# A change to a kernel

A Trainium2 kernel in Tile. Each change is traced through the code before it is run; then its result is given, and at the end why.

## The inputs

From the reference program:

~~~python
kernel_name = 'mk_gnn_resnorm_d1_gnn_r8_db2771'
_drawn_inputs = setup_inputs
def setup_inputs(seed: int=0):
    np.random.seed(seed)
    _w = jnp.asarray
    def _rec_inputs():
        import jax
        import jax.numpy as jnp
        _gk = jax.random.key(seed)
        x = -0.000202 + 1 * jax.random.normal(jax.random.fold_in(_gk, 1), (6250, 128), jnp.float32)
        _s = jax.random.randint(jax.random.fold_in(_gk, 2), (100000,), 0, 6250, jnp.int32)
        _d = jax.random.randint(jax.random.fold_in(_gk, 3), (100000,), 0, 6250, jnp.int32)
        _loop = jnp.arange(6250, dtype=jnp.int32)
        src = jnp.concatenate([_s, _d, _loop])
        dst = jnp.concatenate([_d, _s, _loop])
        _o = jnp.argsort(dst, stable=True)
        src = src[_o]
        dst = dst[_o]
        edge_attr_128 = -6.47781e-05 + 0.999943 * jax.random.normal(jax.random.fold_in(_gk, 11), (206250, 128), jnp.float32)
        return (x, src, dst, edge_attr_128)
    x, src, dst, edge_attr_128 = _rec_inputs()
    def _L0_gnn_setup():
        import jax, jax.numpy as jnp
        import numpy as np
        N_NODES = 6250
        N_EDGES = 200000
        DIM_H = 128
        N_HEADS = 8
        OUT_DIM = DIM_H // N_HEADS
        key = jax.random.key(seed)
        ks = jax.random.split(key, 7)
        scale = 1.0 / np.sqrt(DIM_H)
        return {'h': jax.random.normal(ks[0], (N_NODES, DIM_H), dtype=jnp.float32), 'edge_attr': jax.random.normal(ks[1], (N_EDGES, DIM_H), dtype=jnp.float32), 'WQ': jax.random.normal(ks[2], (DIM_H, DIM_H), dtype=jnp.float32) * scale, 'WK': jax.random.normal(ks[3], (DIM_H, DIM_H), dtype=jnp.float32) * scale, 'WV': jax.random.normal(ks[4], (DIM_H, DIM_H), dtype=jnp.float32) * scale, 'WE': jax.random.normal(ks[5], (DIM_H, DIM_H), dtype=jnp.float32) * scale, 'edge_index': jax.random.randint(ks[6], (2, N_EDGES), 0, N_NODES, dtype=jnp.int64)}
    _L0_gnn_all = _L0_gnn_setup()
    _L0_gnn_in = {k: v for k, v in _L0_gnn_all.items() if k in ('WQ', 'WK', 'WV', 'WE')}
    del _L0_gnn_all
    return {'x': x, 'src': src, 'dst': dst, 'edge_attr_128': edge_attr_128, 'L0_gnn_WQ': _L0_gnn_in['WQ'], 'L0_gnn_WK': _L0_gnn_in['WK'], 'L0_gnn_WV': _L0_gnn_in['WV'], 'L0_gnn_WE': _L0_gnn_in['WE']}
def setup_inputs(seed=0):
    import zlib
    import numpy as np
    out = dict(_drawn_inputs(seed))
    spreads = {}
    factors = {}
    for name, (base, spread) in spreads.items():
        noise = np.random.default_rng([zlib.crc32(name.encode()), seed]).standard_normal(out[name].shape)
        drawn = base * np.exp(spread * noise) if base else spread * noise
        out[name] = jnp.asarray(drawn.astype(out[name].dtype))
    for name, factor in factors.items():
        out[name] = (out[name] * factor).astype(out[name].dtype)
    return out
~~~

## The kernel

This version passes the check below.

~~~python
from contextlib import ExitStack
import concourse.bass as bass
import concourse.tile as tile
from concourse import mybir
from concourse.bass import ds
from concourse._compat import with_exitstack
F32 = mybir.dt.float32
I32 = mybir.dt.int32
BF16 = mybir.dt.bfloat16
U8 = mybir.dt.uint8
AF = mybir.ActivationFunctionType
ALU = mybir.AluOpType
AX = mybir.AxisListType
P = 128
N, E, D, H, DH = 6250, 206250, 128, 8, 16
NT = (E + P - 1) // P
EPAD = NT * P
B = 4
G = 4
HW = 64
HALF = 16
DRIFT = 24
LEFT, RIGHT = 43, 128
XC = LEFT + N + RIGHT
MW = D + H
CH = 8
GB = 14
XB = 12
LOCK = XB + 6
STEP = 3
GLEAD = 2
OHB = (3, 5)
TAIL = 8
LAST = NT - TAIL
QL = N // P
HEAD = 132
NG = (NT + G - 1) // G
AHEAD = 2
EB = 6
SLAG = 2
WT = 8
RC = 16
NJ = (NT + WT - 1) // WT
QW = 42
QP = 3
QROWS = QP * QW
QLOOK = 3
QREG = 16
COL0 = 32
COLP = (13, 5)
COLA = (8, 13)
COLV = (8, 3)
COLL = 8
RING = 4096
SUMS = 8
XT_AT = RING + P
NB = (N + P - 1) // P
def cut_batches():
    out, t = [], 0
    while t < NT:
        k = B
        if t >= NT - TAIL:
            k = 2 if NT - t > 3 else 1
        out.append(range(t, t + k))
        t += k
    return out
def column_tiles():
    batches = cut_batches()
    at = (COL0 + k * COLP[0] // COLP[1] for k in range(len(batches)))
    return [batches[b][-1] for b in at if b < len(batches) and batches[b][-1] < NT - TAIL - 4 * B]
def pair_of(t):
    return (t // (2 * G), t // G % 2) if t < LAST else (NT, 1)
def pair_start(k):
    return (2 * k * G * N + NT // 2) // NT - DRIFT
def window_start(t):
    k, half = pair_of(t)
    return QL * P + HW if k == NT else pair_start(k) + HALF * half
def q_built(j):
    return min(NB, (j * N // NJ + 3 * P - 1) // P)
@with_exitstack
def edge_attention(ctx: ExitStack, tc: tile.TileContext, x, xT, srcT, srcC, dstT, dstB, dst0, bnd, lo, eaT,
                   wq, wkv, we, out, kv, qtab, qs, relD):
    nc = tc.nc
    cp = ctx.enter_context(tc.tile_pool(name="const", bufs=1))
    xT_sb = cp.tile([P, XC], F32, name="xT_sb")
    C0 = min(NT, HEAD)
    src_sb = [cp.tile([P, C0], I32, name="src0"), cp.tile([P, max(1, NT - C0)], I32, name="src1")]
    nc.sync.dma_start(src_sb[0], srcT[:, :C0])
    wkv_sb = cp.tile([D, 2 * D], F32, name="wkv_sb")
    nc.scalar.dma_start(wkv_sb, wkv)
    NX = 6
    cuts = [XC * i // NX for i in range(NX + 1)]
    for a, b in zip(cuts, cuts[1:]):
        nc.sync.dma_start(xT_sb[:, a:b], xT[:, a:b])
    wq_sb = cp.tile([D, D], F32, name="wq_sb")
    we_sb = cp.tile([D, D], F32, name="we_sb")
    nc.scalar.dma_start(we_sb, we)
    nc.scalar.dma_start(wq_sb, wq)
    dst_sb = cp.tile([P, NT], I32, name="dst_sb")
    rel = dst_sb.bitcast(F32)
    ones = cp.tile([P, 1], F32, name="ones")
    nc.vector.memset(ones, 1.0)
    iota_f = cp.tile([P, P], F32, name="iota_f")
    shift = cp.tile([P, 3 * P], F32, name="shift")
    ident = cp.tile([P, P], F32, name="ident")
    halves = [[cp.tile([P, B, P], F32, name=f"onehot{h}{i}") for i in range(OHB[h])] for h in range(2)]
    cnt_i = cp.tile([1, 1], I32, name="cnt_i")
    batches = cut_batches()
    nbat = len(batches)
    col_batches = [t // B for t in column_tiles()]
    col_half = (len(col_batches) + 1) // 2
    col_at = cp.tile([col_half, 2, P], I32, name="col_at")
    def src_col(t):
        return src_sb[0][:, t:t + 1] if t < C0 else src_sb[1][:, t - C0:t - C0 + 1]
    with ExitStack() as fast:
        ip = fast.enter_context(tc.tile_pool(name="init", bufs=1))
        nc.scalar.dma_start(dst_sb[:, :C0], dstT[:, :C0])
        lo_sb = ip.tile([P, NG], I32, name="lo_sb")
        nc.scalar.dma_start(lo_sb, lo)
        io_i = ip.tile([P, 3 * P], I32, name="io_i")
        nc.gpsimd.iota(io_i, pattern=[[1, 3 * P]], base=-P, channel_multiplier=-1)
        io2 = ip.tile([P, P], I32, name="io2")
        nc.gpsimd.iota(io2, pattern=[[1, P]], base=0, channel_multiplier=0)
        nc.vector.tensor_scalar(shift[:HW], io_i[:HW], 0, None, op0=ALU.is_equal)
        nc.vector.tensor_scalar(shift[HW:], io_i[HW:], HALF - HW, None, op0=ALU.is_equal)
        nc.vector.tensor_scalar(ident, io_i[:, P:2 * P], 0, None, op0=ALU.is_equal)
        for h in range(2):
            for tl in halves[h]:
                nc.vector.memset(tl[:, :, HW - HW * h:P - HW * h], 0.0)
        nc.vector.tensor_copy(iota_f, io2)
        dB_sb = [ip.tile([P, WT * P], I32, name="dB_sb", bufs=1)]
        nc.scalar.dma_start(dB_sb[0][:min(P, NJ)], dstB[:min(P, NJ)])
        bnd_c = ip.tile([P, (NJ + P - 1) // P], I32, name="bnd_c")
        nc.scalar.dma_start(bnd_c, bnd[1:].rearrange("o (g p) -> p (o g)", p=P))
        starts = ip.tile([1, NJ], I32, name="starts")
        nc.scalar.dma_start(starts, dst0)
        bnd_r = ip.tile([1, NJ], I32, name="bnd_r")
        nc.scalar.dma_start(bnd_r, bnd[:1, :NJ])
        nc.vector.tensor_tensor(starts, starts, bnd_r, op=ALU.min)
        nc.vector.tensor_scalar(starts, starts, QP, None, op0=ALU.mult)
        third = ip.tile([P, 1], I32, name="third")
        nc.gpsimd.iota(third, pattern=[[0, 1]], base=0, channel_multiplier=21846)
        nc.vector.tensor_scalar(third, third, 16, None, op0=ALU.arith_shift_right)
        node = ip.tile([P, 1], F32, name="node")
        nc.vector.tensor_copy(node, third)
        cn = ip.tile([P, 16], F32, name="cn")
        nc.vector.memset(cn, 0.0)
        counts = []
        def count(rows, cl, vals, hi):
            nc.vector.tensor_scalar(cl, vals, 0.0, float(hi), op0=ALU.max, op1=ALU.min)
            nc.vector.tensor_tensor(cl, cl, vals, op=ALU.is_equal)
            nc.vector.tensor_reduce(cn[:rows, len(counts):len(counts) + 1], cl, axis=AX.X, op=ALU.add)
            counts.append(rows)
        def from_window(i):
            a, k = i * P, min(P, NJ - i * P)
            if i == len(dB_sb):
                dB_sb.append(ip.tile([P, WT * P], I32, name="dB_sb", bufs=1))
                nc.sync.dma_start(dB_sb[i][:k], dstB[a:a + k])
            d = dB_sb[i]
            w = ip.tile([P, 1], F32, name="wq0", bufs=2)
            nc.vector.tensor_tensor(w[:k], d[:k, :1], bnd_c[:k, i:i + 1], op=ALU.min)
            r = ip.tile([P, WT * P], BF16, name="relq", bufs=1)
            nc.vector.tensor_scalar(r[:k], d[:k], w[:k], None, op0=ALU.subtract)
            nc.sync.dma_start(relD[a:a + k], r[:k])
            cl = wp.tile([P, WT * P], F32, name="clq", tag="kvst", bufs=2)
            count(k, cl[:k], r[:k], QW - 1)
        def relative(a, b):
            while a < b:
                g = a // G
                if a % G or b - a < G:
                    e = min(b, (g + 1) * G)
                    nc.vector.tensor_tensor(rel[:, a:e], dst_sb[:, a:e],
                                            lo_sb[:, g:g + 1].to_broadcast([P, e - a]), op=ALU.subtract)
                else:
                    e = b - (b - a) % G
                    k = (e - a) // G
                    nc.vector.tensor_tensor(
                        rel[:, a:e].rearrange("p (g t) -> p g t", t=G),
                        dst_sb[:, a:e].rearrange("p (g t) -> p g t", t=G),
                        lo_sb[:, g:g + k, None].to_broadcast([P, k, G]), op=ALU.subtract)
                a = e
        relative(0, C0)
        def late_loads():
            if NT > C0:
                nc.sync.dma_start(src_sb[1], srcT[:, C0:])
                nc.sync.dma_start(dst_sb[:, C0:], dstT[:, C0:])
        def count_inside():
            W = 4 * 2 * D
            for a in range(0, NT, W):
                e = min(NT, a + W)
                cl = wp.tile([P, W], F32, name="cl", tag="kvst", bufs=2)[:, :e - a]
                count(P, cl, rel[:, a:e], HW - 1)
            nc.vector.tensor_reduce(cn[:, :1], cn, axis=AX.X, op=ALU.add)
            pc = psT.tile([1, 1], F32, name="pc", tag="oT")
            nc.tensor.matmul(pc, cn[:, :1], ones, start=True, stop=True)
            nc.vector.tensor_copy(cnt_i, pc)
        gp = fast.enter_context(tc.tile_pool(name="gather", bufs=GB))
        ep = fast.enter_context(tc.tile_pool(name="edges", bufs=EB))
        wp = fast.enter_context(tc.tile_pool(name="work", bufs=3))
        sp = fast.enter_context(tc.tile_pool(name="sums", bufs=7))
        psE = fast.enter_context(tc.tile_pool(name="psE", bufs=1, space=bass.MemoryType.PSUM))
        psQ = fast.enter_context(tc.tile_pool(name="psQ", bufs=1, space=bass.MemoryType.PSUM))
        psT = fast.enter_context(tc.tile_pool(name="psT", bufs=2, space=bass.MemoryType.PSUM))
        psA = fast.enter_context(tc.tile_pool(name="psA", bufs=2, space=bass.MemoryType.PSUM))
        psX = fast.enter_context(tc.tile_pool(name="psX", bufs=1, space=bass.MemoryType.PSUM))
        iota_p = psX.tile([P, HW], F32, name="iota_p")
        exp_p = psX.tile([P, B, H], F32, name="exp_p")
        nc.vector.tensor_copy(iota_p, iota_f[:, :HW])
        def pair_bank(i, name, shape):
            pool, tag = ((psE, "eps"), (psT, "oT"), (psQ, "qps"), (psT, "oT"))[i % 4]
            return pool.tile(shape, F32, name=name, tag=tag)
        KB = 4
        def table(b0):
            st = wp.tile([P, KB, 2 * D], F32, name="kvst", bufs=2)
            blocks = range(b0, min(NB, b0 + KB))
            for b in blocks:
                n = min(P, N - b * P)
                ps = pair_bank(b, "kvacc", [P, 2 * D])
                made = nc.tensor.matmul(ps[:n], xT_sb[:, LEFT + b * P:LEFT + b * P + n], wkv_sb,
                                        start=True, stop=True)
                if b % 2:
                    nc.vector.tensor_copy(st[:n, b - b0, :], ps[:n])
                else:
                    nc.scalar.copy(st[:n, b - b0, :], ps[:n])
            full = [b for b in blocks if (b + 1) * P <= N]
            if full:
                nc.sync.dma_start(
                    kv[b0 * P:(b0 + len(full)) * P].rearrange("(b p) f -> p b f", p=P),
                    st[:, :len(full), :])
            if len(full) < len(blocks):
                b = blocks[-1]
                nc.sync.dma_start(kv[b * P:N], st[:N - b * P, b - b0, :])
            return made
        manual = []
        xbs, stores, norms, pending, waiting, ready, finished, loaded_x = {}, [], [], [], [], [], [], set()
        built, qwork, loaded, regs, rels = [], [], {}, [], {}
        def q_rows(q):
            n = min(P, N - q * P)
            ps = psT.tile([P, D], F32, name="qrows", tag="oT")
            nc.tensor.matmul(ps[:n], xT_sb[:, LEFT + q * P:LEFT + q * P + n], wq_sb, start=True, stop=True)
            yield ps
            st = wp.tile([P, QP, D], BF16, name="qst", bufs=2)
            r1 = wp.tile([P, D], F32, name="qr1", bufs=2)
            yield nc.vector.tensor_copy(st[:n, 0, :], ps[:n])
            yield nc.vector.tensor_tensor(r1[:n], ps[:n], st[:n, 0, :], op=ALU.subtract)
            yield nc.vector.tensor_copy(st[:n, 1, :], r1[:n])
            yield nc.vector.tensor_tensor(st[:n, 2, :], r1[:n], st[:n, 1, :], op=ALU.subtract)
            nc.sync.dma_start(qs[q * P * QP:(q * P + n) * QP].rearrange("(p s) f -> p s f", s=QP), st[:n])
            built.append(q)
        def build_q(until, now):
            while qwork or (now and len(built) < until):
                if not qwork:
                    qwork.append(q_rows(len(built)))
                if next(qwork[0], None) is None:
                    qwork.pop()
                if not now:
                    break
        def load_q(j):
            if j >= NJ or j in loaded:
                return
            if j % QREG == 0:
                regs[:] = nc.values_load_multi_w_load_instructions(
                    starts[0:1, j:min(NJ, j + QREG)], engines=(mybir.EngineType.SP,),
                    min_val=0, max_val=(N - QW) * QP,
                    skip_runtime_bounds_check_because="starts are bounded by bnd")[1]
            loaded[j] = wp.tile([QROWS, D], BF16, name="qw", bufs=QLOOK + 2)
            nc.sync.dma_start(loaded[j], qs[ds(regs[j % QREG], QROWS), :])
        def load_rel(c):
            if c in rels or c * RC >= NT:
                return
            n = min(RC, NT - c * RC) * P
            rels[c] = wp.tile([QROWS, RC * P], BF16, name="relb", bufs=2)
            nc.sync.dma_start(rels[c][:, :n], relD.rearrange("j e -> (j e)")[None, c * RC * P:c * RC * P + n]
                              .to_broadcast([QROWS, n]))
        chunks, aggs, sums, st8, expanded = {}, {}, {}, {}, {}
        def load_chunk(c):
            if c in chunks or c * CH >= NT:
                return
            n = min(CH, NT - c * CH) * P
            tl = ep.tile([P, CH * P], F32, name="ea")
            nc.sync.dma_start(tl[:, :n], eaT[:, c * CH * P:c * CH * P + n])
            chunks[c] = tl
        def ea_tiles(t, n):
            load_chunk(t // CH)
            j = t % CH * P
            return chunks[t // CH][:, j:j + n * P]
        def lag(b):
            return max(STEP, 12 - (b - LOCK) // 40)
        col_tiles, xT_bytes = {}, xT_sb.bitcast(U8)
        used = [0, 0]
        copied, projected = {}, []
        def columns(eng, b, share=1.0):
            size, runs = COLA if eng is nc.scalar else COLV
            first = 0 if eng is nc.scalar else COLA[0] * COLA[1]
            engine = mybir.EngineType.Activation if eng is nc.scalar else mybir.EngineType.DVE
            copy = eng.copy if eng is nc.scalar else eng.tensor_copy
            due = int((b - COL0 + COLL - 1 + share) * runs * COLP[1] / COLP[0] + 1e-6)
            while copied.get(engine, 0) < min(due, len(col_batches) * runs):
                k, j = divmod(copied.get(engine, 0), runs)
                copied[engine] = copied.get(engine, 0) + 1
                if k not in col_tiles:
                    col_tiles[k] = wp.tile([P, P], F32, name="xcol", bufs=4)
                to, j = col_tiles[k].bitcast(U8), first + j * size
                at = nc.values_load_multi_w_load_instructions(
                    col_at[k % col_half:k % col_half + 1, k // col_half, j:j + size], engines=(engine,),
                    min_val=XT_AT + 4 * LEFT, max_val=XT_AT + 4 * (LEFT + N - 1),
                    skip_runtime_bounds_check_because="edges name nodes")[1]
                for c in range(size):
                    copy(to[:, 4 * (j + c):4 * (j + c) + 4], xT_bytes[:, ds(at[c] - XT_AT, 4)])
        def project_columns(b):
            if b not in col_batches:
                return
            g = gathered[b]
            k = col_batches.index(b)
            pk = psT.tile([P, 2 * D], F32, name="colkv", tag="oT")
            nc.tensor.matmul(pk, col_tiles.pop(k), wkv_sb, start=True, stop=True)
            projected.append((g, pk))
        def place_columns():
            while projected:
                g, pk = projected.pop()
                nc.vector.tensor_copy(g[:, B - 1, :], pk)
        def gather(b, made=None):
            rows, f = (x, D) if b < XB else (kv, 2 * D)
            g = gp.tile([P, B, 2 * D], F32, name="kvrows")
            for i, t in enumerate(batches[b]):
                if b in col_batches and i == B - 1:
                    continue
                k = min(P, (E - t * P + 63) // 64 * 64)
                if k < P:
                    nc.vector.memset(g[k:, i, :], 0.0)
                ins = nc.gpsimd.indirect_dma_start(
                    out=g[:k, i, :f], out_offset=None, in_=rows,
                    in_offset=bass.IndirectOffsetOnAxis(ap=src_col(t)[:k], axis=0))
                if i == 0 and b >= LOCK:
                    made = expanded[b - lag(b)]
                if i == 0 and made is not None:
                    tc.add_manual_dep(ins.ins, made.ins.name,
                                      mybir.DependencyInfo(mybir.DependencyClass.Sync, mybir.DependencyReason.DATA),
                                      reason="gathers keep to TensorE's pace")
            return g
        def project(g, n):
            pt = psT.tile([P, B, P], F32, name="xtps", tag="oT")
            for i in range(n):
                nc.tensor.transpose(pt[:, i, :], g[:, i, :D], ident)
            xgT = wp.tile([P, B, P], F32, name="xgT", tag="kq", bufs=2)
            nc.scalar.copy(xgT[:, :n], pt[:, :n])
            for i in range(0, n, 2):
                k = min(2, n - i)
                pk = pair_bank(i // 2, "kvps", [P, 2, 2 * D])
                for j in range(k):
                    nc.tensor.matmul(pk[:, j, :], xgT[:, i + j, :], wkv_sb, start=True, stop=True)
                nc.scalar.copy(g[:, i:i + k, :], pk[:, :k, :])
        def stage_0(b):
            t0, n = batches[b][0], len(batches[b])
            half = pair_of(t0)[1]
            oh = halves[half][used[half] % OHB[half]]
            used[half] += 1
            nc.vector.tensor_tensor(oh[:, :n, HW * half:HW * half + HW],
                                    iota_p[:, None, :].to_broadcast([P, n, HW]),
                                    rel[:, t0:t0 + n, None].to_broadcast([P, n, HW]), op=ALU.is_equal)
            st8[b] = oh, None
        def stage_0t(b):
            t0, n = batches[b][0], len(batches[b])
            oh = st8[b][0]
            ohT = wp.tile([QROWS, B * P], BF16, name="onehotT", bufs=AHEAD + 2)
            e0 = t0 % RC * P
            nc.vector.tensor_scalar(ohT[:, :n * P], rels[t0 // RC][:, e0:e0 + n * P], node[:QROWS], None,
                                    op0=ALU.is_equal)
            st8[b] = oh, ohT
        def stage_a(b, g):
            t0, n = batches[b][0], len(batches[b])
            if b < XB:
                project(g, n)
            oh, ohT = st8.pop(b)
            pq = psQ.tile([P, B, D], F32, name="qps")
            for i in range(n):
                expanded[b] = nc.tensor.matmul(pq[:, i, :], ohT[:, i * P:i * P + P], loaded[t0 // WT],
                                               start=True, stop=True)
            pe = psE.tile([P, B, D], F32, name="eps")
            ea = ea_tiles(t0, n)
            for i in range(n):
                nc.tensor.matmul(pe[:, i, :], ea[:, i * P:i * P + P], we_sb, start=True, stop=True)
            st8[b] = [n, g, oh, pq, pe]
        def stage_b(b):
            n, g, oh, pq, pe = st8[b]
            t0 = wp.tile([P, B, D], F32, name="kq", bufs=2)
            nc.vector.tensor_tensor(t0[:, :n], g[:, :n, :D], pq[:, :n], op=ALU.mult)
            yield
            t1 = wp.tile([P, B, D], F32, name="kqe", bufs=2)
            nc.vector.tensor_tensor(t1[:, :n], t0[:, :n], pe[:, :n], op=ALU.mult)
            yield
            sc = wp.tile([P, B, H], F32, name="sc")
            nc.vector.tensor_reduce(sc[:, :n], t1[:, :n].rearrange("p b (h d) -> p b h d", h=H),
                                    axis=AX.X, op=ALU.add)
            yield
            nc.vector.tensor_scalar(sc[:, :n], sc[:, :n], -20.0, 20.0, op0=ALU.max, op1=ALU.min)
            st8[b] = [n, g, oh, sc]
        def weigh(b):
            n, g, oh, sc = st8[b]
            nc.scalar.activation(exp_p[:, :n], sc[:, :n], AF.Exp, scale=0.25)
            m = wp.tile([P, B, MW], F32, name="msg")
            nc.scalar.activation(m[:, :n, D:], sc[:, :n], AF.Exp, scale=0.25)
            st8[b] = [n, g, oh, m]
        def windows(q):
            return [(k, pair_start(k) - q * P) for k in range(min(NT, LAST + 2 * G - 1) // (2 * G))
                    if -HW - HALF < pair_start(k) - q * P < P]
        def add_windows(ps, q, first, stop):
            parts = windows(q)
            for i, (k, s) in enumerate(parts):
                nc.tensor.matmul(ps, shift[:, P - s:2 * P - s], sums[k // 2][:, k % 2],
                                 start=first and i == 0, stop=stop and i == len(parts) - 1)
        def finish(j):
            q = 2 * j
            ps = psT.tile([P, 2, MW], F32, name="finps", tag="oT")
            for i in range(2):
                add_windows(ps[:, i], q + i, True, True)
            fin = sp.tile([P, 2, MW], F32, name="fin", bufs=2)
            nc.scalar.copy(fin, ps)
            pending.append(layernorm(nc, sp, fin, xbs.pop(q), out, q, 2, stores))
        def messages(b):
            n, g, oh, m = st8[b]
            nc.vector.tensor_tensor(
                m[:, :n, :D].rearrange("p b (h d) -> p b h d", h=H),
                g[:, :n, D:].rearrange("p b (h d) -> p b h d", h=H),
                exp_p[:, :n, :, None].to_broadcast([P, n, H, DH]), op=ALU.mult)
        def stage_c(b):
            n, g, oh, m = st8.pop(b)
            for i in range(n):
                t = batches[b][i]
                k, half = pair_of(t)
                q = t * N // NT // P
                if q % 2 == 0 and q < NB and q not in loaded_x:
                    loaded_x.add(q)
                    xbs[q] = load_x(nc, sp, x, q, min(2, NB - q))
                final = k == NT
                u = k if final else k // 2
                first = u not in aggs
                if first:
                    aggs[u] = psA.tile([P, 2, MW], F32, name="agg")
                    if final:
                        add_windows(aggs[u][:, 0], QL, True, False)
                tail = k == NT if t == NT - 1 else pair_of(t + 1)[0] != k
                nc.tensor.matmul(aggs[u][:, 0 if final else k % 2], oh[:, i, :], m[:, i, :],
                                 start=not final and t % (2 * G) == 0, stop=tail)
                if tail and final:
                    norms.extend(waiting + pending)
                    waiting.clear()
                    pending.clear()
                    while norms:
                        fill()
                    norms.append(layernorm(nc, sp, aggs.pop(u)[:, :1], xbs.pop(QL), out, QL, 1, stores))
                elif tail and (k % 2 == 1 or t == LAST - 1):
                    sums[u] = sp.tile([P, 2, MW], F32, name="sum", bufs=SUMS)
                    nc.scalar.copy(sums[u][:, :k % 2 + 1], aggs.pop(u)[:, :k % 2 + 1])
                    while len(finished) < QL // 2 and all(v // 2 <= u for v, _ in windows(2 * len(finished) + 1)):
                        ready.append(len(finished))
                        finished.append(u)
        gathered = {b: gather(b) for b in range(2)}
        for b0 in range(0, NB, KB):
            made = table(b0)
            if b0 == 2 * KB:
                load_chunk(0)
            for b in range(len(gathered), min(XB, nbat)):
                if (b - 2 if b < 5 else b) * KB > b0:
                    break
                gathered[b] = gather(b, made=made)
        assert len(gathered) == min(XB, nbat)
        from_window(0)
        build_q(q_built(QLOOK + 2), True)
        nc.sync.dma_start(col_at, srcC.rearrange("(h p) e -> p h e", h=2))
        nc.vector.tensor_scalar(col_at, col_at, 4, XT_AT + 4 * LEFT, op0=ALU.mult, op1=ALU.add)
        load_rel(0)
        for j in range(QLOOK):
            load_q(j)
        qborn, now = [0], [0]
        def fill():
            if qwork and qborn[0] < now[0]:
                build_q(0, False)
            elif norms and next(norms[0], None) is None:
                norms.pop(0)
        held = []
        for b in range(nbat + 3):
            now[0] = b
            if b >= XB and not manual:
                manual.append(fast.enter_context(tc.manual_schedule()))
            held += [(b + SLAG, store) for store in stores]
            stores.clear()
            if held and (held[0][0] <= b or b >= nbat):
                held.pop(0)[1]()
            if b < nbat:
                load_chunk(batches[b][0] // CH + EB - 3)
                load_rel(batches[b][0] // RC + 1)
                load_q(batches[b][0] // WT + QLOOK)
                g = gathered.pop(b)
                if b == min(XB, nbat - 1):
                    late_loads()
                if b == min(XB + 8, nbat - 1):
                    relative(C0, NT)
                if b == 14:
                    from_window(1)
                if b == 0:
                    for i in range(AHEAD):
                        stage_0(i)
                        stage_0t(i)
                stage_a(b, g)
                if b + GLEAD < nbat and b + GLEAD not in gathered:
                    gathered[b + GLEAD] = gather(b + GLEAD)
                columns(nc.scalar, b, 0.5)
            norms.extend(waiting)
            waiting[:] = pending
            pending.clear()
            for j in ready:
                finish(j)
            ready.clear()
            steps = stage_b(b - 1) if 0 <= b - 1 < nbat else iter(())
            next(steps, None)
            if b + AHEAD < nbat:
                stage_0(b + AHEAD)
            fill()
            next(steps, None)
            if b + AHEAD < nbat:
                stage_0t(b + AHEAD)
            fill()
            next(steps, None)
            if 0 <= b - 2 < nbat:
                messages(b - 2)
            place_columns()
            if b < nbat:
                columns(nc.vector, b)
            fill()
            next(steps, None)
            fill()
            if 0 <= b - 1 < nbat:
                weigh(b - 1)
            if b < nbat:
                columns(nc.scalar, b)
            if 0 <= b - 2 < nbat:
                stage_c(b - 2)
            if b < nbat:
                project_columns(b + GLEAD)
                build_q(q_built(min(NJ - 1, batches[b][0] // WT + QLOOK + 2)), True)
                if not qwork and len(built) < q_built(
                        min(NJ - 1, batches[min(nbat - 1, b + 4)][0] // WT + QLOOK + 2)):
                    qwork.append(q_rows(len(built)))
                    next(qwork[0])
                    qborn[0] = b + 1
            if b == min(60, nbat):
                count_inside()
            if b == min(80, nbat + 1):
                inside = nc.values_load(cnt_i[0:1, 0:1], min_val=0, max_val=2 * EPAD,
                                        skip_runtime_bounds_check_because="two counts of EPAD edges")
        while norms:
            fill()
        for store in [f for _, f in held] + stores:
            store()
    with tc.If(inside != 2 * E):
        any_order(tc, x, xT_sb, srcT, dstT, eaT, wq_sb, we_sb, iota_f, out, kv, qtab)
@with_exitstack
def any_order(ctx, tc, x, xT_sb, srcT, dstT, eaT, wq_sb, we_sb, iota_f, out, kv, qtab):
    nc = tc.nc
    ap = ctx.enter_context(tc.tile_pool(name="any", bufs=1))
    lp = ctx.enter_context(tc.tile_pool(name="anyl", bufs=2))
    ps1 = ctx.enter_context(tc.tile_pool(name="anyps", bufs=2, space=bass.MemoryType.PSUM))
    for b in range(NB):
        n = min(P, N - b * P)
        ps = ps1.tile([P, D], F32, name="qtps")
        nc.tensor.matmul(ps[:n], xT_sb[:, LEFT + b * P:LEFT + b * P + n], wq_sb, start=True, stop=True)
        st = lp.tile([P, D], F32, name="qts")
        nc.scalar.copy(st[:n], ps[:n])
        nc.sync.dma_start(qtab[b * P:b * P + n], st[:n])
    acc = ap.tile([P, NB, MW], F32, name="acc")
    nc.vector.memset(acc, 0.0)
    with tc.For_i(0, NT, 1) as t:
        ea = lp.tile([P, P], F32, name="aea")
        nc.sync.dma_start(ea, eaT[:, ds(t * P, P)])
        si = lp.tile([P, 1], I32, name="asi")
        nc.sync.dma_start(si, srcT[:, ds(t, 1)])
        di = lp.tile([P, 1], I32, name="adi")
        nc.sync.dma_start(di, dstT[:, ds(t, 1)])
        df = lp.tile([P, 1], F32, name="adf")
        nc.vector.tensor_copy(df, di)
        qi = lp.tile([P, 1], I32, name="aqi")
        nc.vector.tensor_scalar(qi, df, 0.0, None, op0=ALU.max)
        g = lp.tile([P, 2 * D], F32, name="ag")
        nc.gpsimd.indirect_dma_start(out=g[:], out_offset=None, in_=kv,
                                     in_offset=bass.IndirectOffsetOnAxis(ap=si[:, 0:1], axis=0))
        gq = lp.tile([P, D], F32, name="agq")
        nc.gpsimd.indirect_dma_start(out=gq[:], out_offset=None, in_=qtab,
                                     in_offset=bass.IndirectOffsetOnAxis(ap=qi[:, 0:1], axis=0))
        pe = ps1.tile([P, D], F32, name="aeps")
        nc.tensor.matmul(pe, ea, we_sb, start=True, stop=True)
        nc.vector.tensor_tensor(gq, gq, g[:, :D], op=ALU.mult)
        nc.vector.tensor_tensor(gq, gq, pe, op=ALU.mult)
        sc = lp.tile([P, H], F32, name="asc")
        nc.vector.tensor_reduce(sc, gq.rearrange("p (h d) -> p h d", h=H), axis=AX.X, op=ALU.add)
        nc.vector.tensor_scalar(sc, sc, -20.0, 20.0, op0=ALU.max, op1=ALU.min)
        m = lp.tile([P, MW], F32, name="amsg")
        nc.scalar.activation(m[:, D:], sc, AF.Exp, scale=0.25)
        nc.vector.tensor_tensor(m[:, :D].rearrange("p (h d) -> p h d", h=H),
                                g[:, D:].rearrange("p (h d) -> p h d", h=H),
                                m[:, D:, None].to_broadcast([P, H, DH]), op=ALU.mult)
        dq = lp.tile([P, NB], F32, name="adq")
        nc.vector.tensor_scalar(dq, iota_f[:, :NB], -float(P), df, op0=ALU.mult, op1=ALU.add)
        oh = lp.tile([P, NB, P], F32, name="aoh", bufs=1)
        nc.vector.tensor_tensor(oh, iota_f[:, None, :].to_broadcast([P, NB, P]),
                                dq[:, :, None].to_broadcast([P, NB, P]), op=ALU.is_equal)
        for b0 in range(0, NB, 3):
            k = min(3, NB - b0)
            pa = ps1.tile([P, 3, MW], F32, name="aagg")
            for b in range(k):
                nc.tensor.matmul(pa[:, b, :], oh[:, b0 + b, :], m, start=True, stop=True)
            nc.vector.tensor_tensor(acc[:, b0:b0 + k, :], acc[:, b0:b0 + k, :], pa[:, :k, :], op=ALU.add)
    for b in range(NB):
        stores = []
        for _ in layernorm(nc, lp, acc[:, b:b + 1, :], load_x(nc, lp, x, b, 1), out, b, 1, stores):
            pass
        stores[0]()
def load_x(nc, sp, x, q, k):
    n = min(P, N - q * P)
    xb = sp.tile([P, k, D], F32, name="xb", bufs=2)
    nc.sync.dma_start(xb[:n], x[q * P:q * P + (k - 1) * P + n].rearrange("(b p) f -> p b f", p=n))
    return xb
def layernorm(nc, sp, agg, xb, out, q, k, stores):
    n = min(P, N - q * P)
    def new(name, *w):
        return sp.tile([P, k, *w], F32, name=name, bufs=2)
    rz, h, st, mv, v, y, vh, w = (new(*a) for a in (
        ("rz", H), ("h", D), ("st", 6), ("mv", 2), ("v", 1), ("y", 1), ("vh", 1), ("w", 1)))
    vec = nc.vector
    yield vec.tensor_scalar(rz[:n], agg[:n, :, D:], 1e-6, None, op0=ALU.add)
    yield vec.reciprocal(rz[:n], rz[:n])
    yield vec.tensor_tensor(h[:n].rearrange("p b (h d) -> p b h d", h=H),
                            agg[:n, :, :D].rearrange("p b (h d) -> p b h d", h=H),
                            rz[:n, :, :, None].to_broadcast([n, k, H, DH]), op=ALU.mult)
    yield vec.tensor_tensor(h[:n], h[:n], xb[:n], op=ALU.add)
    for i in range(k):
        yield vec.bn_stats(st[:n, i], h[:n, i])
    for i in range(k):
        yield vec.bn_aggr(mv[:n, i], st[:n, i])
    yield vec.tensor_scalar(v[:n], mv[:n, :, 1:2], 1e-5, None, op0=ALU.add)
    yield vec.tensor_scalar(y[:n].bitcast(I32), v[:n].bitcast(I32), -0.5, float(0x5F3759DF),
                            op0=ALU.mult, op1=ALU.add)
    yield vec.tensor_scalar(vh[:n], v[:n], -0.5, None, op0=ALU.mult)
    for _ in range(3):
        yield vec.tensor_tensor(w[:n], y[:n], y[:n], op=ALU.mult)
        yield vec.tensor_tensor(w[:n], w[:n], vh[:n], op=ALU.mult)
        yield vec.scalar_tensor_tensor(y[:n], w[:n], 1.5, y[:n], op0=ALU.add, op1=ALU.mult)
    for i in range(k):
        yield vec.tensor_scalar(h[:n, i], h[:n, i], mv[:n, i, 0:1], y[:n, i], op0=ALU.subtract, op1=ALU.mult)
    stores.append(lambda: nc.sync.dma_start(
        out[q * P:q * P + (k - 1) * P + n].rearrange("(b p) f -> p b f", p=n), h[:n]))
def kernel(x, src, dst, edge_attr_128, L0_gnn_WQ, L0_gnn_WK, L0_gnn_WV, L0_gnn_WE):
    import numpy as np
    import concourse.bacc as bacc
    from concourse.bass_utils import run_bass_kernel_spmd
    x = np.ascontiguousarray(x)
    src, dst, ea = np.asarray(src), np.asarray(dst), np.asarray(edge_attr_128)
    xT = np.zeros((D, XC), x.dtype)
    xT[:, LEFT:LEFT + N] = x.T
    srcT = np.zeros(EPAD, src.dtype)
    srcT[:E] = src
    dstT = np.full(EPAD, -1, dst.dtype)
    dstT[:E] = dst
    eaT = np.zeros((D, EPAD), ea.dtype)
    eaT[:, :E] = ea.T
    arrays = {
        "x": x,
        "xT": xT,
        "srcT": np.ascontiguousarray(srcT.reshape(NT, P).T),
        "srcC": np.ascontiguousarray(srcT.reshape(NT, P)[(column_tiles() + [0])[:(len(column_tiles()) + 1) // 2 * 2]]),
        "dstT": np.ascontiguousarray(dstT.reshape(NT, P).T),
        "dstB": np.concatenate([dstT, np.full(NJ * WT * P - EPAD, -1, dst.dtype)]).reshape(NJ, WT * P),
        "dst0": np.ascontiguousarray(dstT[None, ::WT * P]),
        "bnd": np.broadcast_to(
            np.array([min(N, P * q_built(j)) - QW for j in range((NJ + P - 1) // P * P)], np.int32),
            (2, (NJ + P - 1) // P * P)).copy(),
        "lo": np.ascontiguousarray(np.broadcast_to(
            np.array([window_start(g * G) for g in range(NG)], np.int32), (P, NG))),
        "eaT": eaT,
        "wq": np.ascontiguousarray(L0_gnn_WQ),
        "wkv": np.ascontiguousarray(np.concatenate([np.asarray(L0_gnn_WK), np.asarray(L0_gnn_WV)], 1)),
        "we": np.ascontiguousarray(L0_gnn_WE),
    }
    nc = bacc.Bacc("TRN2", target_bir_lowering=False, num_devices=1, dynamic_dma_scratch_size=RING)
    args = {k: nc.dram_tensor(k, a.shape, mybir.dt.from_np(a.dtype), kind="ExternalInput").ap()
            for k, a in arrays.items()}
    args["out"] = nc.dram_tensor("out", (N, D), F32, kind="ExternalOutput").ap()
    args["kv"] = nc.dram_tensor("kv", (N, 2 * D), F32, kind="Internal").ap()
    args["qs"] = nc.dram_tensor("qs", (N * QP, D), BF16, kind="Internal").ap()
    args["relD"] = nc.dram_tensor("relD", (NJ, WT * P), BF16, kind="Internal").ap()
    args["qtab"] = nc.dram_tensor("qtab", (N, D), F32, kind="Internal").ap()
    with tile.TileContext(nc) as tc:
        edge_attention(tc, **args)
    r = run_bass_kernel_spmd(nc, [arrays], core_ids=[0])
    return r.results[0]["out"]
~~~

## The check

Each version is built for the chip and then run in the instruction-level simulator with its race detector on. The run must end, and the outputs must be finite and agree with the reference within bounds. A version can fail by a data race, a semaphore race, a deadlock, NaN or inf, wrong values, a read of memory that it has not written, or a refusal by the build. The simulator fills memory that was never written with NaN and refuses most reads of bytes that still belong to an earlier tile. Tile gives a tile its slot at its first write; tiles of one tag take their slots in the order in which the code first writes them, while other ready work may be reordered; a deadlock over slots is found when the kernel is built.

## Change 1, to the kernel above

~~~diff
--- before.py
+++ after.py
@@ -15,7 +15,7 @@
 N, E, D, H, DH = 6250, 206250, 128, 8, 16
 NT = (E + P - 1) // P
 EPAD = NT * P
-B = 4
+B = 8
 G = 4
 HW = 64
 HALF = 16
@@ -24,20 +24,20 @@
 XC = LEFT + N + RIGHT
 MW = D + H
 CH = 8
-GB = 14
-XB = 12
-LOCK = XB + 6
-STEP = 3
-GLEAD = 2
-OHB = (3, 5)
+GB = 8
+XB = 6
+LOCK = XB + 3
+STEP = 2
+GLEAD = 1
+OHB = 5
 TAIL = 8
 LAST = NT - TAIL
 QL = N // P
 HEAD = 132
 NG = (NT + G - 1) // G
-AHEAD = 2
-EB = 6
-SLAG = 2
+AHEAD = 1
+EB = 5
+SLAG = 1
 WT = 8
 RC = 16
 NJ = (NT + WT - 1) // WT
@@ -46,20 +46,20 @@
 QROWS = QP * QW
 QLOOK = 3
 QREG = 16
-COL0 = 32
-COLP = (13, 5)
-COLA = (8, 13)
-COLV = (8, 3)
-COLL = 8
+COL0 = 16
+COLP = (6, 5)
+COLA = (8, 12)
+COLV = (8, 4)
+COLL = 5
 RING = 4096
-SUMS = 8
+SUMS = 16
 XT_AT = RING + P
 NB = (N + P - 1) // P
 def cut_batches():
     out, t = [], 0
     while t < NT:
-        k = B
-        if t >= NT - TAIL:
+        k = B if t + B <= LAST else G
+        if t >= LAST:
             k = 2 if NT - t > 3 else 1
         out.append(range(t, t + k))
         t += k
@@ -103,7 +103,7 @@
     iota_f = cp.tile([P, P], F32, name="iota_f")
     shift = cp.tile([P, 3 * P], F32, name="shift")
     ident = cp.tile([P, P], F32, name="ident")
-    halves = [[cp.tile([P, B, P], F32, name=f"onehot{h}{i}") for i in range(OHB[h])] for h in range(2)]
+    onehots = [cp.tile([P, HW + B * P], F32, name=f"onehot{i}") for i in range(OHB)]
     cnt_i = cp.tile([1, 1], I32, name="cnt_i")
     batches = cut_batches()
     nbat = len(batches)
@@ -124,9 +124,9 @@
         nc.vector.tensor_scalar(shift[:HW], io_i[:HW], 0, None, op0=ALU.is_equal)
         nc.vector.tensor_scalar(shift[HW:], io_i[HW:], HALF - HW, None, op0=ALU.is_equal)
         nc.vector.tensor_scalar(ident, io_i[:, P:2 * P], 0, None, op0=ALU.is_equal)
-        for h in range(2):
-            for tl in halves[h]:
-                nc.vector.memset(tl[:, :, HW - HW * h:P - HW * h], 0.0)
+        for tl in onehots:
+            nc.vector.memset(tl[:, :HW], 0.0)
+            nc.vector.memset(tl[:, HW:].rearrange("p (t n) -> p t n", n=P)[:, :, HW:], 0.0)
         nc.vector.tensor_copy(iota_f, io2)
         dB_sb = [ip.tile([P, WT * P], I32, name="dB_sb", bufs=1)]
         nc.scalar.dma_start(dB_sb[0][:min(P, NJ)], dstB[:min(P, NJ)])
@@ -201,10 +201,11 @@
         psE = fast.enter_context(tc.tile_pool(name="psE", bufs=1, space=bass.MemoryType.PSUM))
         psQ = fast.enter_context(tc.tile_pool(name="psQ", bufs=1, space=bass.MemoryType.PSUM))
         psT = fast.enter_context(tc.tile_pool(name="psT", bufs=2, space=bass.MemoryType.PSUM))
-        psA = fast.enter_context(tc.tile_pool(name="psA", bufs=2, space=bass.MemoryType.PSUM))
+        psA = fast.enter_context(tc.tile_pool(name="psA", bufs=1, space=bass.MemoryType.PSUM))
         psX = fast.enter_context(tc.tile_pool(name="psX", bufs=1, space=bass.MemoryType.PSUM))
-        iota_p = psX.tile([P, HW], F32, name="iota_p")
-        exp_p = psX.tile([P, B, H], F32, name="exp_p")
+        bank = psX.tile([P, HW + B * H], F32, name="bank")
+        iota_p, exp_p = bank[:, :HW], bank[:, HW:].rearrange("p (b h) -> p b h", h=H)
+        agg = psA.tile([P, 2, MW], F32, name="agg")
         nc.vector.tensor_copy(iota_p, iota_f[:, :HW])
         def pair_bank(i, name, shape):
             pool, tag = ((psE, "eps"), (psT, "oT"), (psQ, "qps"), (psT, "oT"))[i % 4]
@@ -285,9 +286,8 @@
             j = t % CH * P
             return chunks[t // CH][:, j:j + n * P]
         def lag(b):
-            return max(STEP, 12 - (b - LOCK) // 40)
+            return max(STEP, 6 - (b - LOCK) // 20)
         col_tiles, xT_bytes = {}, xT_sb.bitcast(U8)
-        used = [0, 0]
         copied, projected = {}, []
         def columns(eng, b, share=1.0):
             size, runs = COLA if eng is nc.scalar else COLV
@@ -339,34 +339,33 @@
                                       reason="gathers keep to TensorE's pace")
             return g
         def project(g, n):
-            pt = psT.tile([P, B, P], F32, name="xtps", tag="oT")
-            for i in range(n):
-                nc.tensor.transpose(pt[:, i, :], g[:, i, :D], ident)
-            xgT = wp.tile([P, B, P], F32, name="xgT", tag="kq", bufs=2)
-            nc.scalar.copy(xgT[:, :n], pt[:, :n])
-            for i in range(0, n, 2):
-                k = min(2, n - i)
-                pk = pair_bank(i // 2, "kvps", [P, 2, 2 * D])
-                for j in range(k):
-                    nc.tensor.matmul(pk[:, j, :], xgT[:, i + j, :], wkv_sb, start=True, stop=True)
-                nc.scalar.copy(g[:, i:i + k, :], pk[:, :k, :])
+            for a in range(0, n, G):
+                h = min(G, n - a)
+                pt = psT.tile([P, G, P], F32, name="xtps", tag="oT")
+                for i in range(h):
+                    nc.tensor.transpose(pt[:, i, :], g[:, a + i, :D], ident)
+                xgT = wp.tile([P, G, P], F32, name="xgT", tag="kq", bufs=2)
+                nc.scalar.copy(xgT[:, :h], pt[:, :h])
+                for i in range(0, h, 2):
+                    k = min(2, h - i)
+                    pk = pair_bank(i // 2, "kvps", [P, 2, 2 * D])
+                    for j in range(k):
+                        nc.tensor.matmul(pk[:, j, :], xgT[:, i + j, :], wkv_sb, start=True, stop=True)
+                    nc.scalar.copy(g[:, a + i:a + i + k, :], pk[:, :k, :])
         def stage_0(b):
             t0, n = batches[b][0], len(batches[b])
-            half = pair_of(t0)[1]
-            oh = halves[half][used[half] % OHB[half]]
-            used[half] += 1
-            nc.vector.tensor_tensor(oh[:, :n, HW * half:HW * half + HW],
+            tl = onehots[b % OHB]
+            nc.vector.tensor_tensor(tl[:, HW:].rearrange("p (t n) -> p t n", n=P)[:, :n, :HW],
                                     iota_p[:, None, :].to_broadcast([P, n, HW]),
                                     rel[:, t0:t0 + n, None].to_broadcast([P, n, HW]), op=ALU.is_equal)
-            st8[b] = oh, None
+            st8[b] = tl, None
         def stage_0t(b):
             t0, n = batches[b][0], len(batches[b])
-            oh = st8[b][0]
-            ohT = wp.tile([QROWS, B * P], BF16, name="onehotT", bufs=AHEAD + 2)
+            ohT = wp.tile([QROWS, B * P], BF16, name="onehotT", bufs=2)
             e0 = t0 % RC * P
             nc.vector.tensor_scalar(ohT[:, :n * P], rels[t0 // RC][:, e0:e0 + n * P], node[:QROWS], None,
                                     op0=ALU.is_equal)
-            st8[b] = oh, ohT
+            st8[b] = st8[b][0], ohT
         def stage_a(b, g):
             t0, n = batches[b][0], len(batches[b])
             if b < XB:
@@ -386,10 +385,10 @@
             t0 = wp.tile([P, B, D], F32, name="kq", bufs=2)
             nc.vector.tensor_tensor(t0[:, :n], g[:, :n, :D], pq[:, :n], op=ALU.mult)
             yield
-            t1 = wp.tile([P, B, D], F32, name="kqe", bufs=2)
+            t1 = t0
             nc.vector.tensor_tensor(t1[:, :n], t0[:, :n], pe[:, :n], op=ALU.mult)
             yield
-            sc = wp.tile([P, B, H], F32, name="sc")
+            sc = wp.tile([P, B, H], F32, name="sc", bufs=2)
             nc.vector.tensor_reduce(sc[:, :n], t1[:, :n].rearrange("p b (h d) -> p b h d", h=H),
                                     axis=AX.X, op=ALU.add)
             yield
@@ -398,7 +397,7 @@
         def weigh(b):
             n, g, oh, sc = st8[b]
             nc.scalar.activation(exp_p[:, :n], sc[:, :n], AF.Exp, scale=0.25)
-            m = wp.tile([P, B, MW], F32, name="msg")
+            m = wp.tile([P, B, MW], F32, name="msg", bufs=2)
             nc.scalar.activation(m[:, :n, D:], sc[:, :n], AF.Exp, scale=0.25)
             st8[b] = [n, g, oh, m]
         def windows(q):
@@ -407,7 +406,7 @@
         def add_windows(ps, q, first, stop):
             parts = windows(q)
             for i, (k, s) in enumerate(parts):
-                nc.tensor.matmul(ps, shift[:, P - s:2 * P - s], sums[k // 2][:, k % 2],
+                nc.tensor.matmul(ps, shift[:, P - s:2 * P - s], sums[k],
                                  start=first and i == 0, stop=stop and i == len(parts) - 1)
         def finish(j):
             q = 2 * j
@@ -433,14 +432,11 @@
                     loaded_x.add(q)
                     xbs[q] = load_x(nc, sp, x, q, min(2, NB - q))
                 final = k == NT
-                u = k if final else k // 2
-                first = u not in aggs
-                if first:
-                    aggs[u] = psA.tile([P, 2, MW], F32, name="agg")
-                    if final:
-                        add_windows(aggs[u][:, 0], QL, True, False)
+                u = (LAST - 1) // (2 * G) + 1 if final else k
+                if final and t == LAST:
+                    add_windows(agg[:, u % 2], QL, True, False)
                 tail = k == NT if t == NT - 1 else pair_of(t + 1)[0] != k
-                nc.tensor.matmul(aggs[u][:, 0 if final else k % 2], oh[:, i, :], m[:, i, :],
+                nc.tensor.matmul(agg[:, u % 2], oh[:, i * P + HW - HW * half:][:, :P], m[:, i, :],
                                  start=not final and t % (2 * G) == 0, stop=tail)
                 if tail and final:
                     norms.extend(waiting + pending)
@@ -448,20 +444,20 @@
                     pending.clear()
                     while norms:
                         fill()
-                    norms.append(layernorm(nc, sp, aggs.pop(u)[:, :1], xbs.pop(QL), out, QL, 1, stores))
-                elif tail and (k % 2 == 1 or t == LAST - 1):
-                    sums[u] = sp.tile([P, 2, MW], F32, name="sum", bufs=SUMS)
-                    nc.scalar.copy(sums[u][:, :k % 2 + 1], aggs.pop(u)[:, :k % 2 + 1])
-                    while len(finished) < QL // 2 and all(v // 2 <= u for v, _ in windows(2 * len(finished) + 1)):
+                    norms.append(layernorm(nc, sp, agg[:, u % 2:u % 2 + 1], xbs.pop(QL), out, QL, 1, stores))
+                elif tail:
+                    sums[k] = sp.tile([P, MW], F32, name="sum", bufs=SUMS)
+                    nc.scalar.copy(sums[k], agg[:, k % 2])
+                    while len(finished) < QL // 2 and all(v <= k for v, _ in windows(2 * len(finished) + 1)):
                         ready.append(len(finished))
-                        finished.append(u)
-        gathered = {b: gather(b) for b in range(2)}
+                        finished.append(k)
+        gathered = {0: gather(0)}
         for b0 in range(0, NB, KB):
             made = table(b0)
             if b0 == 2 * KB:
                 load_chunk(0)
             for b in range(len(gathered), min(XB, nbat)):
-                if (b - 2 if b < 5 else b) * KB > b0:
+                if (2 * b - 1 if b < 3 else 2 * b + 1) * KB > b0 and b0 + KB < NB:
                     break
                 gathered[b] = gather(b, made=made)
         assert len(gathered) == min(XB, nbat)
@@ -494,9 +490,9 @@
                 g = gathered.pop(b)
                 if b == min(XB, nbat - 1):
                     late_loads()
-                if b == min(XB + 8, nbat - 1):
+                if b == min(XB + 4, nbat - 1):
                     relative(C0, NT)
-                if b == 14:
+                if b == 7:
                     from_window(1)
                 if b == 0:
                     for i in range(AHEAD):
@@ -517,9 +513,11 @@
             if b + AHEAD < nbat:
                 stage_0(b + AHEAD)
             fill()
+            fill()
             next(steps, None)
             if b + AHEAD < nbat:
                 stage_0t(b + AHEAD)
+            fill()
             fill()
             next(steps, None)
             if 0 <= b - 2 < nbat:
@@ -527,6 +525,7 @@
             place_columns()
             if b < nbat:
                 columns(nc.vector, b)
+            fill()
             fill()
             next(steps, None)
             fill()
@@ -539,14 +538,14 @@
             if b < nbat:
                 project_columns(b + GLEAD)
                 build_q(q_built(min(NJ - 1, batches[b][0] // WT + QLOOK + 2)), True)
-                if not qwork and len(built) < q_built(
-                        min(NJ - 1, batches[min(nbat - 1, b + 4)][0] // WT + QLOOK + 2)):
+                if b > XB and not qwork and len(built) < q_built(
+                        min(NJ - 1, batches[min(nbat - 1, b + 2)][0] // WT + QLOOK + 2)):
                     qwork.append(q_rows(len(built)))
                     next(qwork[0])
                     qborn[0] = b + 1
-            if b == min(60, nbat):
+            if b == min(30, nbat):
                 count_inside()
-            if b == min(80, nbat + 1):
+            if b == min(40, nbat + 1):
                 inside = nc.values_load(cnt_i[0:1, 0:1], min_val=0, max_val=2 * EPAD,
                                         skip_runtime_bounds_check_because="two counts of EPAD edges")
         while norms:
~~~

### Trace

1. The diff, in order.
 - Constants: `B` 4→8, `GB` 8, `XB` 6, `LOCK` 9, `GLEAD` 1, `AHEAD` 1, `EB` 5, `SUMS` 16, new column rates.
 - `cut_batches`: a batch of `G` before `LAST`.
 - `onehots`: five tiles `[P, 64+1024]` replace `halves`, with two memsets each.
 - `psA` has one buffer holding a single `agg`; `bank` joins `iota_p` and `exp_p`.
 - `project` runs in chunks of four tiles, each with its own `xgT`, tag `kq`, bufs 2.
 - `stage_0` and `stage_0t` use the new one-hot; `onehotT` has bufs 2.
 - `stage_b`: `t1 = t0`; `sc` and `msg` have bufs 2.
 - `stage_c`: `sums[k]` per pair, `agg[:, u % 2]`.
 - Loop: gather pacing, extra `fill()` calls, moved `late_loads`, `relative`, `from_window`, `count_inside`.

2. Batches. NT = 1612, LAST = 1604. Batches 0..199 hold 8 tiles and t=1600 takes `G`=4. The tail from 1604 is cut 2, 2, 2, 1, 1, so there are 206 batches. Each full batch is one pair and one `WT` row, so `loaded[t0 // WT]` covers it, and `t % RC` is 0 or 8, so `rels` covers it.

3. One-hot layout. `oh[:, i * P + HW - HW * half:][:, :P]` for half 0, i=7 spans 960..1087, and the tile is 1088 wide. For half 1 it begins in the previous tile's zeroed 64 columns (for i=0 the leading memset block), then the 64 one-hot columns. The memsets write every zero column before use, and `stage_0` writes only `:HW`. This is correct.

4. PSUM banks. `eps` and `qps` are 8·128·4 = 4096 B, 2 banks each. `oT` is 2 × 1, `agg` 1088 B takes 1, and `bank` 512 B takes 1. The total is 8 of 8, so it fits.

5. `agg`. Pair k accumulates in half k%2 and closes before k+1 starts. The Trainium skill (PSUM page) says `first_mm` clears bits, not data, so a closed half keeps its sums until `nc.scalar.copy(sums[k], agg[:, k % 2])`. The final group has u = 1603//8+1 = 201, half 1, while k=200 uses half 0. ACT reading one half while PE writes the other is within one tile, which Tile serializes by bank. The same holds for `bank`.

6. SBUF, padded bytes: const 66,080; init 11,712; gather 8·8192 = 65,536; edges 20,480. Work is 43,776 (kvst 8192, relb 8192, kq 8192, msg 8704, onehotT 4096, the rest 6400). Sums is 15,552. The total is 223,136, against 229,376 − 4096 = 225,280 with the ring of `RING` bytes. It fits by about 2 KB.

7. Columns. There are 150 column tiles, with 12 scalar runs and 4 vector runs of 8. By the iteration that projects column k, scalar runs due are 10·(4 + floor(6k/5)), between 12k+32 and 12k+40, and 12k+12 are needed. Tiles k..k+3 are live, matching bufs 4. `count_inside` at b=30 takes an `oT` slot while `colkv` for batch 31 is held. A look-ahead `q_rows` there needs len(built) < q_built(37) = 11, and q_built(35) = 11 is already built, so the second slot is free.

8. `sums`: two blocks need starts in a span of 336 nodes at about 31 nodes a pair, about 11 tiles plus one. 16 suffice.

9. `project` against the slots of `kq` and `eps`. Iteration b calls `stage_a(b, g)` before `steps = stage_b(b - 1)`. At b=1 < XB, with n=8, the loop `for a in range(0, n, G)` makes two `xgT` tiles, xa and xb. So the first writes of tag `kq` run in code order: xa(1), xb(1), then `t0` of stage_b(0). The tag has two slots. Does t0(0) get one?

10. t0(0) is third behind xa(1) and xb(1), so it needs xa(1)'s slot released. That release needs every matmul reading xa(1): `nc.tensor.matmul(pk[:, j, :], xgT[:, i + j, :], ...)`. For i=0, `pair_bank(0, ...)` returns psE, tag `eps`, bufs=1.

11. That `eps` slot is held by `pe` of batch 0, written at the end of stage_a(0). Its reader is `nc.vector.tensor_tensor(t1[:, :n], t0[:, :n], pe[:, :n], op=ALU.mult)` in stage_b(0), which needs t0(0) written first.

12. The ring: t0(0) waits for xa(1)'s slot; xa(1) waits for its matmuls into `kvps`; `kvps` waits for pe(0)'s release; pe(0) waits for the product that reads t0(0). Could t0(0) be written earlier? Its inputs are ready, but it lies after xa(1) and xb(1) in the tag's order. Could xb(1) stay unwritten while t0 goes ahead? The order of the tag excludes that too.

13. Contrast with the old code: one `xgT` per batch, so the order was xgT(1), t0(0). The two slots held both at once; t0(0) went ahead, pe(0) was released and the matmuls followed. The second chunk removes that spare slot. At b=0 no ring exists, since ahead of `pe` of batch 0 `eps` holds only table and `kvps` tiles evacuated by ACT copies.

14. Other slots briefly. `onehotT` bufs 2: ohT(b+1) replaces ohT(b−1), read in stage_a(b−1), earlier in the code. `msg` bufs 2: m(b−1) is written in iteration b before stage_c(b−2) reads m(b−2), and m(b−3) was read one iteration earlier; two slots are enough. `t1 = t0` is an in-place elementwise product at equal addresses, which is harmless.

15. Weighing. Layouts, banks, space and columns hold. The ring at batch 1 over `kq` and `eps` does not depend on timing, only on the code order of first writes, and it is met before any value could be compared. The forecast is a deadlock over slots, found at build.

Verdict before the run: it deadlocks (chance of passing: 9 in 100).

### Result

The version deadlocked.

~~~text
DeadlockException: Deadlock detected!
Tile relb_854 (needed by I-855, InstDMACopy from kernel.py::274) is waiting for a slot of tag 'relb' (without tag= or offset=, a tile's tag is its name) of pool 'work' (bufs=2); all of that tag's slots are held by relb_574, relb_700.
Tile kvrows_1147 (needed by I-1150, InstDMACopy from kernel.py::331) is waiting for a slot of tag 'kvrows' (without tag= or offset=, a tile's tag is its name) of pool 'gather' (bufs=8); all of that tag's slots are held by kvrows_1066, kvrows_159, kvrows_212, kvrows_267, kvrows_348, kvrows_401, kvrows_454, kvrows_990.
Tile onehotT_756 (needed by I-757, InstTensorScalarPtr from kernel.py::366) is waiting for a slot of tag 'onehotT' (without tag= or offset=, a tile's tag is its name) of pool 'work' (bufs=2); all of that tag's slots are held by onehotT_630, onehotT_690.
Tile qw_779 (needed by I-780, InstDMACopy from kernel.py::268) is waiting for a slot of tag 'qw' (without tag= or offset=, a tile's tag is its name) of pool 'work' (bufs=5); all of that tag's slots are held by qw_568, qw_570, qw_576, qw_634, qw_702.
Tile qps_666 (needed by I-667, InstMatmult from kernel.py::376) is waiting for a slot of tag 'qps' (without tag= or offset=, a tile's tag is its name) of pool 'psQ' (bufs=1); all of that tag's slots are held by qps_611.
Tile kvps_643 (needed by I-644, InstMatmult from kernel.py::353) is waiting for a slot of tag 'eps' of pool 'psE' (bufs=1); all of that tag's slots are held by eps_620.
Tile ea_852 (needed by I-853, InstDMACopy from kernel.py::282) is waiting for a slot of tag 'ea' (without tag= or offset=, a tile's tag is its name) of pool 'edges' (bufs=5); all of that tag's slots are held by ea_572, ea_632, ea_676, ea_698, ea_777.
Tile kq_686 (needed by I-687, InstTensorTensor from kernel.py::386) is waiting for a slot of tag 'kq' (without tag= or offset=, a tile's tag is its name) of pool 'work' (bufs=2); all of that tag's slots are held by xgT_641, xgT_656.
[cut]
~~~

## Trying a fix

Steps 9 to 12 found this ring. Here kq_686 is t0 of batch 0 at kernel.py::386, its two slots held by xgT_641 and xgT_656, the two chunks of batch 1; kvps_643 waits for the one `eps` slot, held by eps_620, batch 0's `pe`.

~~~diff
--- before.py
+++ after.py
@@ -340,4 +340,5 @@
             return g
         def project(g, n):
+            xgT = wp.tile([P, B, P], F32, name="xgT", tag="kq", bufs=2)
             for a in range(0, n, G):
                 h = min(G, n - a)
@@ -345,11 +346,10 @@
                 for i in range(h):
                     nc.tensor.transpose(pt[:, i, :], g[:, a + i, :D], ident)
-                xgT = wp.tile([P, G, P], F32, name="xgT", tag="kq", bufs=2)
-                nc.scalar.copy(xgT[:, :h], pt[:, :h])
+                nc.scalar.copy(xgT[:, a:a + h], pt[:, :h])
                 for i in range(0, h, 2):
                     k = min(2, h - i)
                     pk = pair_bank(i // 2, "kvps", [P, 2, 2 * D])
                     for j in range(k):
-                        nc.tensor.matmul(pk[:, j, :], xgT[:, i + j, :], wkv_sb, start=True, stop=True)
+                        nc.tensor.matmul(pk[:, j, :], xgT[:, a + i + j, :], wkv_sb, start=True, stop=True)
                     nc.scalar.copy(g[:, a + i:a + i + k, :], pk[:, :k, :])
         def stage_0(b):
~~~

One `xgT` per batch restores the order xgT(1), t0(0), so both fit the two `kq` slots; t0(0) takes the slot of xgT(0), and `pe` of batch 0 can be released. The tile is 4096 bytes, already the tag's slot size because of `t0`, so no space is added. The remaining risk is a later slot fault in the ordered part, at `oT` among `colkv`, `qrows` and `finps`, or the narrow SBUF margin; the counts speak against both. Chance of passing: 77 in 100.

The patched version passed the check.

The run confirms that one `xgT` per batch in tag `kq` clears the ring, as far as the simulator shows, since nothing ran on a chip. The patch cures the fault for the check and adds no order. It gives up only the separate `xgT` of each chunk, in a slot that `t0` already made 4096 bytes wide; `project` still works in chunks of `G`. The code shows no other place to mend.

## Why change 1 failed

The deciding rule is the stated Tile one: slots go at first write, and tiles of one tag are first written in code order. `stage_a(1)` stands before `stage_b(0)`, so every `xgT` of batch 1 comes ahead of `t0` of batch 0. Before the change `project` made one `xgT` per batch, which left `t0` the second of the two slots.

On a chip. The build stops while the instructions are being ordered, so no program exists and nothing reaches a chip.

The trace in hindsight. Steps 9 to 12 decided it. Step 13 correctly names the old one-chunk order. Step 7's range "between 12k+32 and 12k+40" holds: after the last `columns(nc.scalar, b)` before the projection, due is 10·(4 + floor(6k/5)), which is 12k+40 at k=0, 12k+38 at k=1 and 80 = 12k+32 at k=4. The patched version's pass settles the doubts over PSUM banks, space, columns, `sums` and the one-hot layout, as far as the simulator shows. No second fault showed behind the first.

To carry over. When a change makes more tiles of a tag per call than before, list the first writes of that tag in code order against its number of slots and check whether a later tile of the tag is needed to free a slot, here the single `eps` slot, that the earlier tiles' readers wait for.
